# A change to a kernel

A Trainium2 kernel in raw Bass. Each change is traced through the code before it is run; then its result is given, and at the end why.

## The inputs

From the reference program:

~~~python
kernel_name = 'mk_flamingo_gated_d2_seqx_r4_119c44'
~~~

The reference program's inputs, by name, type and shape:

~~~text
x: float32 [4, 512, 256]
ctx_1024: float32 [4, 1601, 256]
g_xattn: float32 [2]
g_ffn: float32 [2]
L0_xattn_Wq_c: float32 [256, 256]
L0_xattn_bq_c: float32 [256]
L0_xattn_Wk_s: float32 [256, 256]
L0_xattn_bk_s: float32 [256]
L0_xattn_Wv_s: float32 [256, 256]
L0_xattn_bv_s: float32 [256]
L0_xattn_Wq_s: float32 [256, 256]
L0_xattn_bq_s: float32 [256]
L0_xattn_Wk_c: float32 [256, 256]
L0_xattn_bk_c: float32 [256]
L0_xattn_Wv_c: float32 [256, 256]
L0_xattn_bv_c: float32 [256]
L0_xattn_Wg: float32 [256, 512]
L0_xattn_bg: float32 [256]
L0_ffn_router_w: float32 [256, 8]
L0_ffn_up_w: float32 [8, 256, 1024]
L0_ffn_down_w: float32 [8, 1024, 256]
L1_xattn_Wq: float32 [256, 256]
L1_xattn_bq: float32 [256]
L1_xattn_Wk: float32 [256, 256]
L1_xattn_bk: float32 [256]
L1_xattn_Wv: float32 [256, 256]
L1_xattn_bv: float32 [256]
L1_xattn_Wo: float32 [256, 256]
L1_xattn_bo: float32 [256]
L1_ffn_gate_w: float32 [256, 8]
L1_ffn_gate_b: float32 [8]
L1_ffn_w1: float32 [8, 256, 1024]
L1_ffn_b1: float32 [8, 1024]
L1_ffn_w2: float32 [8, 1024, 256]
L1_ffn_b2: float32 [8, 256]
~~~

## The kernel

This version passes the check below. Parts that the changes do not touch are left out, as marked.

~~~python
from contextlib import ExitStack
import numpy as np
import concourse.bass as bass
from concourse import mybir
F32 = mybir.dt.float32
F16 = mybir.dt.float16
I32 = mybir.dt.int32
F32R = mybir.dt.float32r
ALU = mybir.AluOpType
ACT = mybir.ActivationFunctionType
AX = mybir.AxisListType
P = 128
BATCH, TOK, D = 4, 512, 256
CTX = 1601
KD = D // P
TT = TOK // P
NT = BATCH * TT
CHUNKS = 4
CW = 2 * -(-CTX // (2 * CHUNKS))
CTXP = CHUNKS * CW
CLAST = CTX - (CHUNKS - 1) * CW
CT = -(-CTX // P)
CTX_C, CTX_R = 2 * KD, -(-CT // TT)
SLOTS = TT + 2
CREM = CTX - (CT - 1) * P
E, H = 8, 1024
HT = H // P
TOP = (4, 2)
EPS = 1e-5
SCALE = 1.0 / float(np.sqrt(np.float32(D)))
BLOCK = 256
BT = BLOCK // P
NB = BATCH * TOK // BLOCK
M = NB * BT
SPARE = BATCH * TOK
ROWS = SPARE + BLOCK
ROW = D + E
STAGE = 1024
NSTAGE = 3
_COLS = [
# ... lines 41 to 45 left out
COL = {}
# ... lines 47 to 50 left out
NCOL = _at
PAIRED = COL["bk_s"][0], COL["router1"][1]
def f32(ap):
    return ap.bitcast(F32)
class Queue:
    def __init__(self, sem):
        self.sem, self.steps, self.count = sem, [], 0
    def do(self, step, after=()):
        need = {}
        for sem, value in after:
            if value > need.get(sem.name, (None, 0))[1]:
                need[sem.name] = (sem, value)
        self.steps.append((step, list(need.values())))
        self.count += 1
        return (self.sem, self.count)
    def plain(self, step):
        self.steps.append(("plain", step))
    def only_if(self, register, above):
        self.steps.append(("if", register, above, self.count))
    def end_ifs(self):
        self.steps.append(("end", self.count))
    def last(self):
        return (self.sem, self.count)
    def emit(self, engine):
        self.at, self.registers = 0, {}
        self._emit(engine, {}, 0)
# ... lines 77 to 104 left out
class Loads:
    def __init__(self):
        self.steps, self.total = [], {}
    def do(self, dst, src, sem, after=()):
        self.total[sem.name] = self.total.get(sem.name, 0) + 16
        self.steps.append((dst, src, sem, list(after)))
        return (sem, self.total[sem.name])
    def emit(self, engine):
        passed = {}
        for dst, src, sem, after in self.steps:
            for s, value in after:
                if passed.get(s.name, 0) < value:
                    engine.wait_ge(s, value)
                    passed[s.name] = value
            engine.dma_start(dst, src).then_inc(sem, 16)
class Buf:
    def __init__(self, *aps):
        self.aps = aps
        self.ready, self.free = [], []
    @property
    def hi(self):
        return self.aps[0]
    @property
    def lo(self):
        return self.aps[1]
    @property
    def ap(self):
        return self.aps[0]
class Ring:
    def __init__(self, bufs):
        self.bufs, self.n = bufs, 0
    def take(self):
        b = self.bufs[self.n % len(self.bufs)]
        self.n += 1
        return b
def build(nc, t, out):
    ctx = ExitStack()
    with ctx:
        def sem(name):
            return ctx.enter_context(nc.semaphore(name))
        pe, act, dve, pool = (Queue(sem(f"{n}_steps")) for n in ("pe", "act", "dve", "pool"))
        loads = Loads()
        engines = (pe, act, dve, pool)
        def sb(name, shape, dtype=F32, stack=ctx):
            return stack.enter_context(nc.sbuf_tensor(name, shape, dtype))
        def pair(name, shape, stack=ctx):
            hi, lo = sb(name + "_hi", shape, F32R, stack), sb(name + "_lo", shape, F32R, stack)
            whole = tuple(slice(None) for _ in shape)
            return Buf(hi[whole], lo[whole])
        ps = ctx.enter_context(nc.psum_tensor("banks", [P, 8, 512], F32))
        small = sb("small", [P, NCOL])
# ... lines 156 to 162 left out
        before, ones, places, tiles_m = (half[:, i * P:i * P + n] for i, n in enumerate((P, P, P, M)))
        xn = Buf(sb("xn", [P, TT, ROW])[:, :, :])
        turned = pair("turned", [P, KD, TOK])
        chosen = sb("chosen", [P, NT, E], F16)
        earlier = sb("earlier", [P, NT + 1, E], F16)
        lists = sb("lists", [P, E * M])
        shared = [sb(f"onehot{i}", [P, E * P], F16) for i in range(2)]
        onehot = Ring([Buf(s[:, :].rearrange("p (e q) -> p e q", e=E)) for s in shared])
        pairwise = shared[0][:, :].bitcast(F32)
        above, same = (pairwise[:, i * TT * E * E:(i + 1) * TT * E * E].rearrange("p (t a b) -> p t a b", t=TT, a=E)
# ... lines 173 to 186 left out
            def __init__(self, name):
                self.stats = sb(name + "_stats", [P, TT, 6])
                self.moments = sb(name + "_moments", [P, TT, 2])
                self.rstd = sb(name + "_rstd", [P, TT])
                self.free = []
# ... lines 192 to 196 left out
        s_acc = [sem(f"residual_out{i}") for i in range(2)]
        slots = Ring([Buf(stage[:, i, :]) for i in range(NSTAGE)])
        for i, s in enumerate(slots.bufs):
            s.sem = sem(f"stage{i}_in")
        def col(name, i=None, n=1):
            a, b = COL[name]
            return small[:, a:b] if i is None else small[:, a + i:a + i + n]
        ident = col("ident")
        t_small = loads.do(small[:, :], t["small"], s_small)
        rows_d = [nc.dram_tensor(f"rows{i}", (ROWS, ROW), F32, kind="Internal").ap() for i in range(2)]
        acc_d = [nc.dram_tensor("residual0", (ROWS, D), F32, kind="Internal").ap(), out]
        t_half, t_b2 = (s_half, 16), (s_b2, 16)
        def later_loads():
            loads.do(half[:, :], t["half"], s_half)
            loads.do(b2[:, :], t["b2"], s_b2)
            zeros = f32(turned.hi).rearrange("p k t -> p (k t)")[:, 0:BT * ROW].rearrange("p (t d) -> p t d", t=BT)
            t_zero = dve.do(lambda e: e.memset(zeros, 0.0))
            for i in range(2):
                for d, w, q in ((rows_d[i], ROW, s_rows[i]), (acc_d[i], D, s_acc[i])):
                    turned.free.append(loads.do(d[SPARE:ROWS, :].rearrange("(t p) d -> p t d", p=P), zeros[:, :, 0:w],
                                                q, [t_zero]))
        t_mh = pool.do(lambda e: e.memset(minus_half[:, :], -0.5))
# ... lines 219 to 224 left out
        small_p.ready = [t_sp]
        def pcol(name, i, n):
            a = COL[name][0] - PAIRED[0] + i
            return small_p.hi[:, a:a + n], small_p.lo[:, a:a + n]
        def fetch(src, n):
            slot = slots.take()
            slot.ready = [loads.do(slot.ap[:, :n], src, slot.sem, slot.free)]
            return slot, n
        def convert(piece, hi, lo, after, first=dve, second=pool):
            slot, n = piece
            view = slot.ap[:, :n]
            if len(hi.shape) == 3:
                view = view.rearrange("p (a b) -> p a b", a=hi.shape[1])
            copy = (lambda e: e.activation(hi, view, ACT.Copy)) if first is act else (lambda e: e.tensor_copy(hi, view))
            made = first.do(copy, [*slot.ready, *after])
            made = second.do(lambda e: e.tensor_tensor(lo, view, f32(hi), ALU.subtract), [made, *after])
            slot.free = [made]
            return made
        def bring(src, n, hi, lo, after, first=dve, second=pool):
            return convert(fetch(src, n), hi, lo, after, first, second)
        def three(e, dst, lhs, rhs, first, last):
            for n, (a, b) in enumerate(((lhs[0], rhs[0]), (lhs[0], rhs[1]), (lhs[1], rhs[0]))):
                mm = e.matmul(dst, a, b, start=first and n == 0, stop=last and n == 2, skip_group_check=True)
            return mm
        def split(src, hi, lo, after, bias=None):
            if bias is None:
                a = act.do(lambda e: e.activation(hi, src, ACT.Copy), after)
                return dve.do(lambda e: e.tensor_tensor(lo, src, f32(hi), ALU.subtract), [a, *after])
            a = act.do(lambda e: e.activation(hi, src, ACT.Identity, bias=bias), after)
            return dve.do(lambda e: e.scalar_tensor_tensor(lo, src, bias, f32(hi), ALU.add, ALU.subtract), [a, *after])
        def norm_measure(nb, x, ready):
            for i in range(TT):
                v = dve.do(lambda e, i=i: e.bn_stats(nb.stats[:, i, :], x.ap[:, i, :]), [*ready, *nb.free])
            for i in range(TT):
                v = dve.do(lambda e, i=i: e.bn_aggr(nb.moments[:, i, :], nb.stats[:, i, :]), [v])
            v = dve.do(lambda e: e.tensor_scalar(nb.rstd[:, :], nb.moments[:, :, 1], EPS, None, ALU.add), [v])
            nb.ready = [pool.do(lambda e: e.tensor_tensor(nb.rstd[:, :], nb.rstd[:, :], minus_half[:, :], ALU.pow), [v, t_mh])]
        def norm_apply(nb, x):
            for i in range(TT):
                v1 = dve.do(lambda e, i=i: e.tensor_scalar(xn.ap[:, i, 0:D], x.ap[:, i, :], nb.moments[:, i, 0:1],
                                                           nb.rstd[:, i:i + 1], ALU.subtract, ALU.mult),
                            [*nb.ready, *x.ready, *xn.free])
            xn.ready, xn.free, nb.free = [v1], [], [v1]
        def norm_turn(dst, banks):
            made = []
            for k in range(KD):
                bank = banks.take()
                def turn(e, k=k, bank=bank):
                    for i in range(TT):
                        mm = e.transpose(bank.ap[:, i * P:(i + 1) * P], xn.ap[:, i, k * P:(k + 1) * P], ident)
                    return mm
                m = pe.do(turn, [*xn.ready, *bank.free])
                bank.free = [split(bank.ap, dst.hi[:, k, :], dst.lo[:, k, :], [m, *dst.free])]
                made += bank.free
            xn.free = [m]
            dst.ready, dst.free = made, []
        def barrier():
            return [q.last() for q in engines]
        class Operands:
            def __init__(self, layer, free):
                n = f"a{layer}_"
                self.layer, self.stack = layer, ExitStack()
                self.weights = pair(n + "weights", [P, t[f"aw{layer}"].shape[1]], self.stack)
                self.ctx_c = pair(n + "ctx_cols", [P, KD, CTXP], self.stack)
                self.ctx_r = pair(n + "ctx_rows", [P, CT, D], self.stack)
                for b in (self.weights, self.ctx_c, self.ctx_r):
                    b.free = list(free)
                self.w_ready = {}
                self.first = dve if layer == 0 else act
            def fetch_weights(self, i, first=None, second=pool):
                a, b = i * STAGE, (i + 1) * STAGE
                w, piece = self.weights, fetch(t[f"aw{self.layer}"][:, i * STAGE:(i + 1) * STAGE], STAGE)
                def rest():
                    self.w_ready[i] = [convert(piece, w.hi[:, a:b], w.lo[:, a:b], w.free, first or self.first, second)]
                return rest
            def load_weights(self, i, first=None, second=pool):
                self.fetch_weights(i, first, second)()
            def context(self, b, first=None, other=pool):
                c_, r_, first = self.ctx_c, self.ctx_r, first or self.first
                def some_cols(k, h, second):
                    half = CTXP // 2
                    c = slice(h * half, (h + 1) * half)
                    piece = fetch(t["ctx_cols"][b, :, k, c], half)
                    def rest():
                        ready = convert(piece, c_.hi[:, k, c], c_.lo[:, k, c], c_.free, first, second)
                        c_.ready = [*c_.ready, ready] if (k, h) != (0, 0) else [ready]
                    return rest
                def some_rows(a, second):
                    m = min(TT, CT - a)
                    piece = fetch(t["ctx_rows"][b, :, a:a + m, :], m * D)
                    def rest():
                        ready = convert(piece, r_.hi[:, a:a + m, :], r_.lo[:, a:a + m, :], r_.free, first, second)
                        r_.ready = [*r_.ready, ready] if a else [ready]
                    return rest
                return ([lambda k=k, h=h: some_cols(k, h, (pool, other)[h]) for k in range(KD) for h in range(2)]
                        + [lambda a=a: some_rows(a, (pool, other)[a // TT % 2]) for a in range(0, CT, TT)])
        def attention(layer, ops, start, x_d, x_there):
            st = ExitStack()
            two_way = layer == 0
            n = f"a{layer}_"
            gate_col = tanh_g[:, 2 * 0 + layer:2 * 0 + layer + 1]
            weights, ctx_c, ctx_r, w_ready = ops.weights, ops.ctx_c, ops.ctx_r, ops.w_ready
            xl = pair(n + "xl", [P, KD, TOK], st)
            y = None if two_way else pair(n + "y", [P, KD, TOK], st)
            s0, s1, s3, s4 = (pair(n + f"cols{i}", [P, KD, TOK], st) for i in range(4))
            s2 = turned
            probs = Ring([Buf(sb(n + f"probs{i}", [P, CTXP], F32, st)[:, :]) for i in range(2)])
            pt = Ring([pair(n + f"probs_t{i}", [P, TOK], st) for i in range(3)])
            pt_tail = pair(n + "probs_t_tail", [P, P], st)
            mixed = Ring([Buf(sb(n + f"mixed{i}", [P, D], F32, st)[:, :]) for i in range(2)])
            work = Buf(sb(n + "work", [P, KD, TOK], F32, st)[:, :, :])
            pc = Buf(sb(n + "pc", [P, TT, TOK], F32, st)[:, :, :]) if two_way else None
            xs_ = [Buf(sb(n + f"x{i}", [P, TT, D], F32, st)[:, :, :]) for i in range(2 if two_way else 3)]
            rrow = work.ap[0:1, 0, :]
            rcol = Buf(sb(n + "rcol", [P, TT], F32, st)[:, :])
            NS = 4
            cells = [[Buf(sb(n + f"cell{i}_{j}", [P, 2], F32, st)[:, :]) for j in range(NS)] for i in range(4)]
            top, nbias, sums, rinv = (Ring(c) for c in cells)
            everything = [xl, s0, s1, s3, s4, *xs_, work, rcol, *probs.bufs, *pt.bufs, pt_tail, *mixed.bufs]
            everything += [b for c in cells for b in c] + ([pc] if two_way else [y])
            for b in everything:
                b.free = list(start)
            s2.free = [*s2.free, *start]
            bank = [Buf(ps[:, i, :]) for i in range(8)]
            for b in bank:
                b.free = list(start)
            banks = Ring(bank[4:7])
            mix_bank = bank[7]
            score_banks = bank[:4]
            def wt(i, k, a=0, n=P):
                o = (i * KD + k) * D + a
                return weights.hi[:, o:o + n], weights.lo[:, o:o + n]
            def start_loads(number):
                for _ in range(number):
                    if to_load:
                        to_load.pop(0)()()
            def load_sel(b, which):
                s4.ready = [bring(t["ctx_picked"][b, which], KD * TOK, s4.hi, s4.lo, s4.free)]
            def project(w, src, dst, bias, ready=None):
                made = []
                for m in range(KD):
                    bk = banks.take()
                    def mms(e, m=m, bk=bk):
                        for k in range(KD):
                            mm = three(e, bk.ap, wt(w, k, m * P), (src.hi[:, k, :], src.lo[:, k, :]), k == 0, k == KD - 1)
                        return mm
                    p = pe.do(mms, [*w_ready[w // 2], *src.ready, *bk.free])
                    bk.free = [split(bk.ap, dst.hi[:, m, :], dst.lo[:, m, :], [p, *dst.free], bias and bias(m))]
                    made += bk.free
                src.free = [p]
                dst.ready, dst.free = made, []
                return p
            def query_bias(q, name):
                bk = banks.take()
                def mms(e):
                    for k in range(KD):
                        mm = three(e, bk.ap[0:1, :], pcol(name, k, 1), (q.hi[:, k, :], q.lo[:, k, :]), k == 0, k == KD - 1)
                    return mm
                p = pe.do(mms, [*small_p.ready, *q.ready, *bk.free])
                a = act.do(lambda e: e.activation(rrow, bk.ap[0:1, :], ACT.Copy), [p, *work.free])
                bk.free = [a]
                bk2 = banks.take()
                def turn(e):
                    for i in range(TT):
                        mm = e.transpose(bk2.ap[:, i:i + 1], rrow[:, i * P:(i + 1) * P], ident[0:1, 0:1])
                    return mm
                p2 = pe.do(turn, [a, *bk2.free])
                work.free = [p2]
                v = dve.do(lambda e: e.tensor_copy(rcol.ap, bk2.ap[:, 0:TT]), [p2, *rcol.free])
                bk2.free = [v]
                rcol.ready, rcol.free = [v], []
                return p
            class Tile:
                pass
            def scores(i, g):
                o = Tile()
                sb_free = [z for bk in score_banks for z in bk.free]
                def mms(e):
                    for c in range(CHUNKS):
                        for k in range(KD):
                            mm = three(e, ps[:, c, 0:CW], (g.hi[:, k, i * P:(i + 1) * P], g.lo[:, k, i * P:(i + 1) * P]),
                                       (ctx_c.hi[:, k, c * CW:(c + 1) * CW], ctx_c.lo[:, k, c * CW:(c + 1) * CW]),
                                       k == 0, k == KD - 1)
                    return mm
                p = pe.do(mms, [*g.ready, *ctx_c.ready, *sb_free])
                mx, nb, sm, ri = top.take(), nbias.take(), sums.take(), rinv.take()
                o.p, o.rinv = probs.take(), ri
                v = dve.do(lambda e: e.tensor_reduce(mx.ap[:, 0:1], ps[:, 0:CHUNKS, 0:CW], AX.XY, ALU.max), [p, *mx.free])
                r = rcol.ap[:, i:i + 1]
                v2 = dve.do(lambda e: e.tensor_tensor(mx.ap[:, 1:2], mx.ap[:, 0:1], r, ALU.add), [v, *rcol.ready])
                v3 = dve.do(lambda e: e.tensor_scalar(nb.ap[:, 0:1], r, mx.ap[:, 1:2], SCALE, ALU.subtract, ALU.mult),
                            [v2, *nb.free])
                rcol.free = [v3]
                o.peak, o.softmax = v, (i, mx, nb, sm, v3)
                o.scored = p
                return o
            def softmax(o):
                i, mx, nb, sm, v3 = o.softmax
                full = (CHUNKS - 1) * CW
                a1 = act.do(lambda e: e.activation(o.p.ap[:, 0:full].rearrange("p (c w) -> p c w", w=CW),
                                                   ps[:, 0:CHUNKS - 1, 0:CW], ACT.Exp, bias=nb.ap[:, 0:1], scale=SCALE,
                                                   accum_out=sm.ap[:, 0:1]), [v3, *o.p.free, *sm.free])
                a2 = act.do(lambda e: e.activation(o.p.ap[:, full:CTX], ps[:, CHUNKS - 1, 0:CLAST], ACT.Exp,
                                                   bias=nb.ap[:, 0:1], scale=SCALE, accum_out=sm.ap[:, 1:2]), [v3])
                mx.free, nb.free, sm.ready = [v3], [a2], [a2]
                o.sums = sm
                for bk in score_banks:
                    bk.free = [o.peak, a2]
                o.p.ready = [a1, a2]
            groups = [list(range(a, min(a + TT, CT))) for a in range(0, CT, TT)]
            def turn_probs(o):
                o.turned = []
                for kts in groups:
                    bk, dst = banks.take(), pt_tail if kts[-1] == CT - 1 else pt.take()
                    w = CREM if kts[-1] == CT - 1 else P
                    def mms(e, kts=kts, bk=bk, w=w):
                        for j, kt in enumerate(kts):
                            mm = e.transpose(bk.ap[0:w, j * P:(j + 1) * P], o.p.ap[:, kt * P:kt * P + w], ident)
                        return mm
                    p = pe.do(mms, [*o.p.ready, *bk.free])
                    c = len(kts) * P
                    s = split(bk.ap[0:w, 0:c], dst.hi[0:w, 0:c], dst.lo[0:w, 0:c], [p, *dst.free])
                    bk.free, dst.ready, dst.free = [s], [s], []
                    o.turned.append((kts, dst, w, dst.ready))
                o.p.free = [p]
            def mix(o):
                for kts, dst, w, ready in o.turned:
                    def mms(e, kts=kts, dst=dst, w=w):
                        for j, kt in enumerate(kts):
                            c = slice(j * P, (j + 1) * P)
                            mm = three(e, mix_bank.ap[:, 0:D], (dst.hi[0:w, c], dst.lo[0:w, c]),
                                       (ctx_r.hi[0:w, kt, :], ctx_r.lo[0:w, kt, :]), kt == 0, kt == CT - 1)
                        return mm
                    p = pe.do(mms, [*ready, *ctx_r.ready, *mix_bank.free])
                    dst.free = [p]
                sm, ri = o.sums, o.rinv
                v = dve.do(lambda e: e.tensor_tensor(ri.ap[:, 1:2], sm.ap[:, 0:1], sm.ap[:, 1:2], ALU.add), [*sm.ready, *ri.free])
                ri.ready = [dve.do(lambda e: e.reciprocal(ri.ap[:, 0:1], ri.ap[:, 1:2]), [v])]
                sm.free = [v]
                o.mixed = mixed.take()
                a = act.do(lambda e: e.activation(o.mixed.ap, mix_bank.ap[:, 0:D], ACT.Copy, scale=o.rinv.ap[:, 0:1]),
                           [p, *o.rinv.ready, *o.mixed.free])
                mix_bank.free = [a]
                o.rinv.free = [a]
                o.mixed.ready = [a]
                o.multiplied = p
            def turn_mixed(i, o, dst):
                bk = banks.take()
                def mms(e):
                    for k in range(KD):
                        mm = e.transpose(bk.ap[:, k * P:(k + 1) * P], o.mixed.ap[:, k * P:(k + 1) * P], ident)
                    return mm
                p = pe.do(mms, [*o.mixed.ready, *bk.free])
                c = slice(i * P, (i + 1) * P)
                s = split(bk.ap[:, 0:KD * P].rearrange("p (k q) -> p k q", k=KD), dst.hi[:, :, c], dst.lo[:, :, c],
                          [p, *(dst.free if i == 0 else [])])
                bk.free, o.mixed.free = [s], [p]
                dst.ready = [s]
            def attend(g, dst, fill):
                tiles = []
                for i in range(TT + 2):
                    if 1 <= i <= TT:
                        turn_probs(tiles[i - 1])
                    if i < TT:
                        tiles.append(scores(i, g))
                        ctx_c.free = g.free = [tiles[i].scored]
                    if i >= 2:
                        turn_mixed(i - 2, tiles[i - 2], dst)
                    if i < TT:
                        softmax(tiles[i])
                    fill(i)
                    if 1 <= i <= TT:
                        mix(tiles[i - 1])
                        ctx_r.free = [tiles[i - 1].multiplied]
                dst.free = []
            def load_x(b):
                xb = xs_[b % len(xs_)]
                src = x_d[b * TOK:(b + 1) * TOK, :].rearrange("(t p) d -> p t d", p=P)
                xb.ready, xb.free = [loads.do(xb.ap, src, s_x[b % len(xs_)], [*xb.free, *x_there])], []
                return xb
            if two_way:
                WQ, WK, WV, WQS, WKC, WVC, WG = range(7)
                names = ("bq_c", "bk_s", "bv_s")
            else:
                WQ, WK, WV, WO = range(4)
# ... lines 510 to 512 left out
            def project_queries(b):
                project(WQ, xls[b % 2], s0, lambda m: col(names[0], m))
            def project_keys(b):
                project(WK, s0, gs[b % 2], None)
                s0.free = [query_bias(s0, names[1])]
# ... lines 518 to 537 left out
            for b in range(BATCH):
                more = b + 1 < BATCH
                def back_keys():
                    project(WKC, xl, s3, lambda m: col("bk_c", m))
                    made = []
                    for h in range(2):
                        bk = banks.take()
                        def mms(e, h=h, bk=bk):
                            for j in range(2):
                                c = slice((2 * h + j) * P, (2 * h + j + 1) * P)
                                for k in range(KD):
                                    mm = three(e, bk.ap[:, j * D:(j + 1) * D], (xl.hi[:, k, c], xl.lo[:, k, c]),
                                               wt(WVC, k, 0, D), k == 0 and j == 0, k == KD - 1)
                            return mm
                        p = pe.do(mms, [*w_ready[WVC // 2], *xl.ready, *bk.free])
                        bk.free = [split(bk.ap, s0.hi[:, h, :], s0.lo[:, h, :], [p, *s0.free])]
                        made += bk.free
                    s0.ready, s0.free, xl.free = made, [], [p]
                def back_queries():
                    project(WQS, s4, s1, lambda m: col("bq_s", m))
# ... lines 558 to 561 left out
                if more:
                    def next_x(b=b):
                        nonlocal x_next
                        x_next = load_x(b + 1)
                    fills[TT - 1 if two_way else 0].append(next_x)
                    fills[TT].append(lambda: norm_measure(norm_in, x_next, x_next.ready))
                    fills[TT + 1].append(lambda: norm_apply(norm_in, x_next))
                    if not two_way:
                        to_load += ops.context(b + 1)
# ... lines 571 to 578 left out
                if two_way:
                    for which in range(2):
# ... lines 581 to 585 left out
                        for i in range(TT):
                            bk = score_banks[i]
                            def mms(e, i=i, bk=bk):
                                c = slice(i * P, (i + 1) * P)
                                for k in range(KD):
                                    mm = three(e, bk.ap, (s1.hi[:, k, c], s1.lo[:, k, c]),
                                               (s3.hi[:, k, :], s3.lo[:, k, :]), k == 0, k == KD - 1)
                                return mm
                            p = pe.do(mms, [*s1.ready, *s3.ready, *bk.free])
                            mx, nb, sm, ri = top.take(), nbias.take(), sums.take(), rinv.take()
                            pr = probs.take()
                            v = dve.do(lambda e, bk=bk, mx=mx: e.tensor_reduce(mx.ap[:, 0:1], bk.ap, AX.X, ALU.max),
                                       [p, *mx.free])
# ... lines 599 to 622 left out
                    project(WV, s2, s1, lambda m: col(names[2], m))
                    acc = score_banks[0:KD]
                    turned_pc = []
                    def turn_pc(j):
                        bk, dst = banks.take(), pt.take()
                        def mms(e):
                            for i in range(TT):
                                mm = e.transpose(bk.ap[:, i * P:(i + 1) * P], pc.ap[:, i, j * P:(j + 1) * P], ident)
                            return mm
                        p = pe.do(mms, [*pc.ready, *bk.free])
                        s = split(bk.ap, dst.hi, dst.lo, [p, *dst.free])
                        bk.free, dst.ready = [s], [s]
                        turned_pc.append((dst, p))
                    turn_pc(0)
                    turn_pc(1)
                    for j in range(TT):
                        dst = turned_pc[j][0]
                        def mms(e, j=j, dst=dst):
                            for m in range(KD):
                                o = (j % 2) * D + m * P
                                mm = three(e, acc[m].ap, (s0.hi[:, j // 2, o:o + P], s0.lo[:, j // 2, o:o + P]),
                                           (dst.hi, dst.lo), j == 0, j == TT - 1)
                            return mm
                        p = pe.do(mms, [*dst.ready, *s0.ready, *[z for q in acc for z in q.free]])
                        dst.free = [p]
                        if j + 2 < TT:
# ... lines 649 to 663 left out
                    made = []
                    gate_banks = [banks.take() for _ in range(KD)]
                    for src, f0 in ((s1, 0), (s3, KD)):
                        for m in range(KD):
                            bk = gate_banks[m]
                            def mms(e, m=m, bk=bk, src=src, f0=f0):
                                for k in range(KD):
                                    o = (WG * KD + f0 + k) * D + m * P
                                    mm = three(e, bk.ap, (weights.hi[:, o:o + P], weights.lo[:, o:o + P]),
                                               (src.hi[:, k, :], src.lo[:, k, :]), f0 + k == 0, f0 + k == 2 * KD - 1)
                                return mm
                            p = pe.do(mms, [*w_ready[WG // 2], *src.ready, *(bk.free if f0 == 0 else [])])
                            if f0:
                                a = act.do(lambda e, m=m, bk=bk: e.activation(work.ap[:, m, :], bk.ap, ACT.Tanh,
                                                                              bias=half_bg[:, m:m + 1], scale=0.5),
                                           [p, *work.free, t_bg])
                                bk.free = [a]
                                made.append(a)
                    t_gate = p
                    v = dve.do(lambda e: e.scalar_tensor_tensor(diff, work.ap, 1.0, diff, ALU.add, ALU.mult),
# ... lines 684 to 693 left out
                    for h in range(2):
                        bk = banks.take()
                        def turn(e, h=h, bk=bk):
                            for j in range(2):
                                c = slice((2 * h + j) * P, (2 * h + j + 1) * P)
                                for k in range(KD):
                                    o = j * D + k * P
                                    mm = e.transpose(bk.ap[:, o:o + P], work.ap[:, k, c], ident)
                            return mm
                        p = pe.do(turn, [*work.ready, *bk.free])
                        xs = xb.ap[:, 2 * h:2 * h + 2, :].rearrange("p t d -> p (t d)")
                        v = dve.do(lambda e, bk=bk, xs=xs: e.scalar_tensor_tensor(xs, bk.ap, gate_col, xs, ALU.mult, ALU.add),
# ... lines 706 to 711 left out
                else:
# ... lines 713 to 715 left out
                    for m in range(KD):
                        bk = banks.take()
                        def mms(e, m=m, bk=bk):
                            for k in range(KD):
                                mm = three(e, bk.ap, wt(WV, k, m * P), (s2.hi[:, k, :], s2.lo[:, k, :]), k == 0, k == KD - 1)
                            return mm
                        p = pe.do(mms, [*w_ready[WV // 2], *s2.ready, *bk.free])
                        v = dve.do(lambda e, m=m, bk=bk, xl_b=xl_b: e.scalar_tensor_tensor(
                            work.ap[:, m, :], bk.ap, col(names[2], m), f32(xl_b.hi)[:, m, :], ALU.add, ALU.add),
                            [p, *work.free])
                        bk.free = [v]
                        v = dve.do(lambda e, m=m, xl_b=xl_b: e.tensor_tensor(work.ap[:, m, :], work.ap[:, m, :],
                                                                             f32(xl_b.lo)[:, m, :], ALU.add), [v])
                        made.append(split(work.ap[:, m, :], y.hi[:, m, :], y.lo[:, m, :], [v, *y.free]))
                    s2.free = [p]
                    xl_b.free = [*xl_b.free, v]
# ... lines 732 to 737 left out
                    def output(xb=xb):
                        for h in range(2):
                            bk = banks.take()
                            def mms(e, h=h, bk=bk):
                                for j in range(2):
                                    c = slice((2 * h + j) * P, (2 * h + j + 1) * P)
                                    for k in range(KD):
                                        mm = three(e, bk.ap[:, j * D:(j + 1) * D], (y.hi[:, k, c], y.lo[:, k, c]),
                                                   wt(WO, k, 0, D), k == 0 and j == 0, k == KD - 1)
                                return mm
                            p = pe.do(mms, [*w_ready[WO // 2], *y.ready, *bk.free])
                            xs = xb.ap[:, 2 * h:2 * h + 2, :].rearrange("p t d -> p (t d)")
                            v = dve.do(lambda e, bk=bk, xs=xs: e.scalar_tensor_tensor(xs, bk.ap, gate_col, xs, ALU.mult,
# ... lines 751 to 765 left out
                if more:
                    for i in range(2):
                        fills[i].append(lambda: start_loads(1))
                    for i, piece in enumerate(pieces):
                        fills[i].append(piece)
                    xb = x_next
            if not two_way:
                pieces.pop(0)()
            core_done = barrier()
            st.close()
            ops.stack.close()
            return core_done, pieces, bank, banks
        routed = []
        def route(layer, b, xb, banks):
# ... lines 780 to 782 left out
            def find_logits():
                norm_turn(turned, banks)
                bk = banks.take()
                def mms(e):
                    for k in range(KD):
                        mm = three(e, bk.ap[0:E, :], pcol(f"router{layer}", k * E, E),
                                   (turned.hi[:, k, :], turned.lo[:, k, :]), k == 0, k == KD - 1)
                    return mm
                p = pe.do(mms, [*small_p.ready, *turned.ready, *bk.free])
                turned.free = [p]
                s["logits"] = act.do(lambda e: e.activation(logits_row, bk.ap[0:E, :], ACT.Copy), [p, *routed])
                bk.free = [s["logits"]]
            def choose():
                bk = banks.take()
                def turn(e):
                    for i in range(TT):
                        mm = e.transpose(bk.ap[:, i * E:(i + 1) * E], logits_row[:, i * P:(i + 1) * P], ident[0:E, 0:E])
                    return mm
                p = pe.do(turn, [s["logits"], *bk.free])
                lg = bk.ap[:, 0:TT * E].rearrange("p (t e) -> p t e", e=E)
                if layer == 0:
# ... lines 804 to 828 left out
            def weigh():
# ... lines 830 to 839 left out
                if layer == 0:
                    send_residual()
                bk = banks.take()
                def mms(e):
                    i = b * TT
                    e.matmul(bk.ap[:, 0:TT * E], before, chosen[:, i:i + TT, :].rearrange("p t e -> p (t e)"), start=True,
                             stop=False, skip_group_check=True)
                    return e.matmul(bk.ap[:, 0:TT * E], ones, earlier[:, i:i + TT, :].rearrange("p t e -> p (t e)"),
                                    start=False, stop=True, skip_group_check=True)
                p = pe.do(mms, [s["earlier"], t_half, *bk.free])
                v = dve.do(lambda e: e.scalar_tensor_tensor(place[:, :], bk.ap[:, 0:TT * E], 1.0,
                                                            ch.rearrange("p t e -> p (t e)"), ALU.add, ALU.mult), [p, *routed])
# ... lines 852 to 866 left out
            def send_residual():
                dst = acc_d[layer][b * TOK:(b + 1) * TOK, :].rearrange("(t p) d -> p t d", p=P)
                xb.free = [loads.do(dst, xb.ap, s_acc[layer], xb.ready)]
            def turn_weights():
                bk = banks.take()
                def turn(e):
                    for i in range(TT):
                        mm = e.transpose(bk.ap[0:E, i * P:(i + 1) * P], xn.ap[:, i, D:ROW], ident)
                    return mm
                p = pe.do(turn, [s["weights"], *bk.free])
                xn.free.append(p)
                s["turned"] = act.do(lambda e: e.activation(logits_row, bk.ap[0:E, :], ACT.Copy), [p, *routed])
                bk.free = [s["turned"]]
            def add_biases():
                for h in range(2):
                    bk = banks.take()
                    def mms(e, h=h, bk=bk):
                        for j in range(2):
                            c = slice((2 * h + j) * P, (2 * h + j + 1) * P)
                            mm = e.matmul(bk.ap[:, j * D:(j + 1) * D], logits_row[:, c], b2[:, :],
                                          start=j == 0, stop=True, skip_group_check=True)
                        return mm
                    p = pe.do(mms, [s["turned"], t_b2, *bk.free])
                    xs = xb.ap[:, 2 * h:2 * h + 2, :].rearrange("p t d -> p (t d)")
                    v = dve.do(lambda e, bk=bk, xs=xs: e.tensor_tensor(xs, xs, bk.ap, ALU.add), [p, *xb.ready])
# ... lines 892 to 894 left out
            def mark(i):
                oh = onehot.take()
                oh.ready = [dve.do(lambda e: e.tensor_tensor(
                    oh.ap, places.unsqueeze(1).to_broadcast([P, E, P]),
                    part_h[:, i, :].unsqueeze(2).to_broadcast([P, E, P]), ALU.is_equal), [s["part"], *xb.ready, *oh.free])]
                s[i] = oh
            def put(i):
                oh, bk = s[i], banks.take()
                def mms(e):
                    for x_ in range(E):
                        mm = e.matmul(bk.ap[:, x_ * M:(x_ + 1) * M], oh.ap[:, x_, :], tokens_at[:, i, x_, :],
                                      start=x_ == 0, stop=x_ == E - 1, skip_group_check=True)
                    return mm
                p = pe.do(mms, [s["at"], *oh.ready, *bk.free])
                before_ = [s["listed"]] if "listed" in s else routed
                if b == 0 and i == 0:
# ... lines 911 to 917 left out
            def weigh_and_place():
                weigh()
                if layer == 1:
                    turn_weights()
                mark(0)
            def put_first():
                if layer == 1:
                    add_biases()
                put(0)
                mark(1)
            def put_second():
                put(1)
                mark(2)
                mark(3)
            def put_rest():
                put(2)
                put(3)
            assert TT == 4
            return [find_logits, choose, weigh_and_place, put_first, put_second, put_rest]
        def finish_lists(banks):
            bk = banks.take()
            p = pe.do(lambda e: e.matmul(bk.ap[:, 0:E], ones, earlier[:, NT, :], start=True, stop=True,
                                         skip_group_check=True), [*routed, *bk.free])
            c = dve.do(lambda e: e.tensor_copy(counts_i[:, :], bk.ap[0:1, 0:E]), [p, *routed])
            bk.free = [c]
            spare = col("spare").unsqueeze(1).to_broadcast([P, E * NB, BT])
            ls = lists[:, :].rearrange("p (a t) -> p a t", t=BT)
            t_ = place3.rearrange("p (a t) -> p a t", t=BT)
            v = dve.do(lambda e: e.scalar_tensor_tensor(t_, ls, 0.0, spare, ALU.is_equal, ALU.mult), [*routed])
            v = dve.do(lambda e: e.scalar_tensor_tensor(list_i[:, :], lists[:, :], -1.0, place3, ALU.add, ALU.add), [v])
            return [v], [c]
        def experts(layer, start, pieces, bank, banks, prefetch):
            st = ExitStack()
            n = f"m{layer}_"
# ... lines 952 to 969 left out
            def free_memory(*bufs):
                for b in bufs:
                    b.free = list(start)
            free_memory(*ups, *downs)
            def fetch_expert(e_, piece):
                h = HT // 2
                if piece < KD:
                    return fetch(up_d[e_].rearrange("(k p) f -> p k f", p=P)[:, piece, :], H)
                a = (piece - KD) * h
                return fetch(down_d[e_].rearrange("(f p) d -> p f d", p=P)[:, a:a + h, :], h * D)
            def convert_expert(e_, piece, fetched, first=dve, second=dve):
                u, d, h = ups[e_ % 2], downs[e_ % 2], HT // 2
                if piece < KD:
                    u.ready = [convert(fetched, u.hi[:, piece, :], u.lo[:, piece, :], u.free, first, pool)]
                else:
                    a = (piece - KD) * h
                    d.ready = [convert(fetched, d.hi[:, a:a + h, :], d.lo[:, a:a + h, :], d.free, first, second)]
# ... lines 987 to 1005 left out
            def counters(e, r):
                for key in ("adds", "others0", "others1"):
                    r[key] = e.alloc_register(n + key)
                    e.reg_mov(r[key], 0)
            pool.plain(counters)
            def others_in(i):
                def step(e):
                    e.wait_ge(others[i].sem, e.snap(pool.registers[f"others{i}"]))
                    e.wait_ge(pool.sem, before_step)
                    return e.nop()
                before_step = pool.count
                return pool.do(step)
            def gather_done(e_, j):
                g = others[j % 2] if j else firsts[e_ % 2]
                g.ready = [others_in(j % 2) if j else (g.sem, g.count)]
                return g
# ... lines 1022 to 1024 left out
                def step(e):
                    for i in range(BT):
                        e.indirect_dma_start(out=g.ap[:, i, :], out_offset=None, in_=rows_d[layer],
                                             in_offset=bass.IndirectOffsetOnAxis(ap=rows[i], axis=0)).then_inc(g.sem, 16)
                    if j:
                        r = pool.registers[f"others{j % 2}"]
                        e.reg_add(r, r, 16 * BT)
                    e.wait_ge(pool.sem, before_step)
                    return e.nop()
# ... lines 1034 to 1040 left out
            def add_done():
                def step(e):
                    e.wait_ge(s_add, e.snap(pool.registers["adds"]))
                    e.wait_ge(pool.sem, before_step)
                    return e.nop()
                before_step = pool.count
                return pool.do(step)
            def add():
                def step(e):
                    for i in range(BT):
                        e.indirect_dma_start(out=acc_d[layer], out_offset=bass.IndirectOffsetOnAxis(ap=i_out.ap[:, i:i + 1], axis=0),
                                             in_=y.ap[:, i, :], in_offset=None, compute_op=ALU.add).then_inc(s_add, 16)
                    e.reg_add(pool.registers["adds"], pool.registers["adds"], 16 * BT)
                    e.wait_ge(pool.sem, before_step)
                    return e.nop()
                before_step = pool.count
                pool.do(step, [acc_ready, *y.ready, *i_out.ready])
            def now_is_before():
                w_prev.ready = [dve.do(lambda e: e.tensor_copy(w_prev.ap, w_now.ap), [*w_prev.free, *w_now.ready])]
                i_prev.ready = [dve.do(lambda e: e.tensor_copy(i_prev.ap, i_now.ap), [*i_prev.free, *i_now.ready])]
# ... lines 1061 to 1067 left out
                def turn(e):
                    for i in range(BT):
                        for k in range(KD):
                            c = k * BLOCK + i * P
                            mm = e.transpose(x_bank.ap[:, c:c + P], g.ap[:, i, k * P:(k + 1) * P], ident)
                    return mm
# ... lines 1074 to 1082 left out
                def mms(e):
                    for k in range(KD):
                        mm = three(e, dst, (u.hi[:, k, fs], u.lo[:, k, fs]), (xt.hi[:, k, :], xt.lo[:, k, :]),
                                   k == 0, k == KD - 1)
                    return mm
# ... lines 1088 to 1094 left out
            def down(e_, f):
                d, hb = downs[e_ % 2], hidden[f]
                def mms(e):
                    for i in range(BT):
                        mm = three(e, y_bank.ap[:, i * D:(i + 1) * D], (hb.hi[:, i * P:(i + 1) * P], hb.lo[:, i * P:(i + 1) * P]),
                                   (d.hi[:, f, :], d.lo[:, f, :]), f == 0 and i == 0, f == HT - 1)
                    return mm
                p = pe.do(mms, [*d.ready, *hb.ready, *y_bank.free])
                hb.free = d.free = y_bank.ready = [p]
            def block_out():
                for i in range(BT):
                    a = act.do(lambda e, i=i: e.activation(y.ap[:, i, :], y_bank.ap[:, i * D:(i + 1) * D], ACT.Copy,
                                                           scale=w_prev.ap[:, i:i + 1]),
                               [*y_bank.ready, *w_prev.ready, *y.free])
                v = dve.do(lambda e: e.tensor_copy(i_out.ap, i_prev.ap), [*i_prev.ready, *y.free])
                y_bank.free, w_prev.free, i_prev.free, y.ready, i_out.ready = [a], [a], [v], [a], [v]
# ... lines 1111 to 1115 left out
            def get_counts(e, r):
                for sem_, value in counts_ready:
                    e.wait_ge(sem_, value)
                for e_ in range(E):
                    r[e_] = e.snap(e.value_load(counts_i[0:1, e_:e_ + 1], min_val=0, max_val=BATCH * TOK))
# ... lines 1121 to 1188 left out
        def _(e):
            loads.emit(e)
            e.wait_ge(*done)
        @block.tensor
        def _(e):
            pe.emit(e)
        @block.scalar
        def _(e):
            act.emit(e)
        @block.vector
        def _(e):
            dve.emit(e)
        @block.gpsimd
        def _(e):
            pool.emit(e)
def columns(w):
    a, b = w.shape
    return w.reshape(a // P, P, b).transpose(1, 0, 2).reshape(P, -1)
def kernel(**inputs):
# ... lines 1208 to 1235 left out
    def vec(v):
        return v.reshape(-1, P).T
    def rows_of(v):
        return np.broadcast_to(v.reshape(1, -1), (P, v.size))
# ... lines 1240 to 1251 left out
    a["half"] = np.concatenate([np.triu(np.ones((P, P)), 1), np.ones((P, P)), np.tile(np.arange(P), (P, 1)),
                                np.tile(np.arange(M), (P, 1))], axis=1).astype(np.float16)
    nc = _bacc.Bacc("TRN2", target_bir_lowering=False, num_devices=1)
    arrays, handles = {}, {}
    for name, v in a.items():
        v = np.ascontiguousarray(v)
        arrays[f"in_{name}"] = v
        handles[name] = nc.dram_tensor(f"in_{name}", v.shape, mybir.dt.from_np(v.dtype), kind="ExternalInput").ap()
    out = nc.dram_tensor("out_x", (ROWS, D), F32, kind="ExternalOutput").ap()
# ... lines 1261 to 1264 left out
~~~

## The check

Each version is built for the chip and then run in the instruction-level simulator with its race detector on. The run must end, and the outputs must be finite and agree with the reference within bounds. A version can fail by a data race, a semaphore race, a deadlock, NaN or inf, wrong values, a read of memory that it has not written, or a refusal by the build. The simulator fills memory that was never written with NaN and refuses most reads of bytes that still belong to an earlier tile. The race detector takes semaphore waits and drains, with what follows from them, as order. Queue order serves between TensorE's matmuls and transposes, except in the row-tile case below; on another engine it does not order a compute instruction's write after an earlier compute instruction's read, whatever the distance. It also counts as data races, when nothing orders them, two engines on one PSUM bank and 32-partition quadrant, reads included; two matmuls from different row tiles of one tiling mode into one bank and quadrant; and two Pool instructions in which different Q7 cores both read or both write the same 16 partitions, the cores being counted from each operand's start partition. A wait on an engine's compute instruction covers its earlier compute instructions. Most reads of SBUF or PSUM bytes last written under another tensor's name are refused, padding included.

## Change 1, to the kernel above

~~~diff
--- before.py
+++ after.py
@@ -349,7 +349,9 @@
             for b in bank:
                 b.free = list(start)
             banks = Ring(bank[4:7])
-            mix_bank = bank[7]
+            mix_bank, tail_bank = bank[7], Buf(ps[:, 7, D:D + P])
+            assert CT % TT == 1
+            tail_bank.free = list(start)
             score_banks = bank[:4]
             def wt(i, k, a=0, n=P):
                 o = (i * KD + k) * D + a
@@ -435,8 +437,8 @@
             def turn_probs(o):
                 o.turned = []
                 for kts in groups:
-                    bk, dst = banks.take(), pt_tail if kts[-1] == CT - 1 else pt.take()
-                    w = CREM if kts[-1] == CT - 1 else P
+                    tail = kts[-1] == CT - 1
+                    bk, dst, w = (tail_bank, pt_tail, CREM) if tail else (banks.take(), pt.take(), P)
                     def mms(e, kts=kts, bk=bk, w=w):
                         for j, kt in enumerate(kts):
                             mm = e.transpose(bk.ap[0:w, j * P:(j + 1) * P], o.p.ap[:, kt * P:kt * P + w], ident)
@@ -455,7 +457,7 @@
                             mm = three(e, mix_bank.ap[:, 0:D], (dst.hi[0:w, c], dst.lo[0:w, c]),
                                        (ctx_r.hi[0:w, kt, :], ctx_r.lo[0:w, kt, :]), kt == 0, kt == CT - 1)
                         return mm
-                    p = pe.do(mms, [*ready, *ctx_r.ready, *mix_bank.free])
+                    p = pe.do(mms, [*ready, *ctx_r.ready, *mix_bank.free, *tail_bank.free])
                     dst.free = [p]
                 sm, ri = o.sums, o.rinv
                 v = dve.do(lambda e: e.tensor_tensor(ri.ap[:, 1:2], sm.ap[:, 0:1], sm.ap[:, 1:2], ALU.add), [*sm.ready, *ri.free])
~~~

### Trace

1. The hunks, in order.
- Hunk 1: `tail_bank = Buf(ps[:, 7, D:D + P])`, columns 256 to 383 of PSUM bank 7, the bank of `mix_bank`, which uses columns 0 to 255; an assert on `CT % TT`; `tail_bank.free = list(start)`.
- Hunk 2: in `turn_probs`, the last group transposes into `tail_bank` instead of `banks.take()`; the ring of banks 4 to 6 advances three times per tile, not four.
- Hunk 3: every matmul step in `mix` also waits on `tail_bank.free`.

2. Numbers. CT = ceil(1601/128) = 13, TT = 4, so 13 % 4 = 1 and the assert holds. `groups` = [0..3], [4..7], [8..11], [12]. CREM = 1601 − 1536 = 65. The tail transpose writes `bk.ap[0:65, 0:128]`: bank 7, columns 256 to 383, partitions 0 to 64, quadrants 0 to 2. It is fp32, inside one bank, and starts at partition 0. `split` reads exactly those bytes, with `c` = 128, under the same tensor name `banks`. Shape, legality and first write are settled.

3. Who touches bank 7. TensorE: the tail transpose and the `mix` matmuls into `mix_bank.ap[:, 0:D]`. ScalarE: the `Copy` in `split` of the tail, and the scaled `Copy` of `mix_bank.ap[:, 0:D]` into `o.mixed.ap`, on all four quadrants. VectorE: the subtract in `split`. The Trainium skill, PSUM — Partial Sum Buffer, states that two engines on one bank and quadrant collide even at disjoint columns, so each pair needs a wait.

4. Order of tracing in `attend`. i=0: scores(0), softmax(0). i=1: turn_probs(0), scores(1), softmax(1), mix(0). i=2: turn_probs(1), scores(2), turn_mixed(0), softmax(2), mix(1). i=4: turn_probs(3), turn_mixed(2), mix(3). i=5: turn_mixed(3).

5. Do the `mix` matmuls meet the split of the tail? `turn_probs` sets `bk.free = [s]`, with `s` the VectorE subtract, which waited on the ScalarE copy `a`. With hunk 3, the kt = 0 step of mix(0) waits on that `s`, so both readers are finished before TensorE writes columns 0 to 255. The added `*tail_bank.free` closes this pair.

6. Do the written-bits of the accumulation survive? On TensorE the order is tail transpose(0), the thirteen kt steps of mix(0), tail transpose(1). Matmuls complete in program order, `start` is set at kt = 0 and clears the bits of bank 7, and no transpose falls inside the group. The sum is intact.

7. Does tail transpose(1) meet ScalarE's read of mix(0)? The read is `a = act.do(... mix_bank.ap[:, 0:D] ...)`, recorded in `mix_bank.free = [a]`. The transpose waits on `[*o.p.ready, *bk.free]`. It does not wait on `mix_bank.free`. The candidates for an indirect order:
- `o.p.ready` = a1, a2 of softmax(1), traced at i=1 before mix(0), so earlier on ScalarE than the read.
- `tail_bank.free` = the split of tail(0), earlier still.
- Waits that earlier TensorE steps passed: the three full groups of turn_probs(1) wait on the `free` of the ring banks. Those were last set by splits in turn_probs(0) or by pieces in `fill(1)`, all traced before mix(0).

8. Can the ring carry a later wait? Between mix(0) and the tail of turn_probs(1), ScalarE gets only the splits of groups 0 to 2 of tile 1, which do follow the read in its queue. `banks = Ring(bank[4:7])` has three entries, so the three takes land on three different banks and no transpose among them waits on one of these splits. In the unchanged code the fourth take reused the bank of group 0 and waited on its split; the tail now takes nothing from the ring. The `dst.free` waits sit on the splits, not on TensorE. So nothing orders the TensorE write to quadrants 0 to 2 of bank 7 against the ScalarE read of the same bank and quadrants.

9. Later trips. At i=3, tail transpose(2) waits on softmax(2), traced before mix(1); the ring waits come from turn_probs(1), turn_mixed(0) and `fill(2)`, also before mix(1). At i=4 the same holds against mix(2). Across batches the first tail waits on a softmax traced after mix(3), which covers that read. The gap stands three times per `attend`.

10. Remaining places. No deadlock: mix waits on a split whose transpose is earlier on TensorE. The shifted ring phase is harmless, since every take waits on its bank's `free`. The VectorE subtract of tail(1) waits on a ScalarE copy behind the read of mix(0). No SBUF or PSUM space is added. `_emit` and the filling of `fills` are partly left out; the verdict rests on the printed waits.

11. Weighing. The one fault is the unordered pair of steps 7 and 8, a missing wait on every schedule, first met in layer 0, batch 0, at i=2. It should be reported as a PSUM bank conflict on bank 7 before any output is compared.

Verdict before the run: it fails with a data race (chance of passing: 7 in 100).

### Result

The version failed with a data race.

~~~text
PsumBankConflict: PSUM bank conflict (core 0): Activation READ(banks) and the earlier PE WRITE(banks) both use PSUM bank 7, partitions 0-31, and nothing orders them: the earlier instruction is PE instruction #191 and engine Activation is only synchronized with PE instructions through #178.
Prior Instruction I-598 :  PE Matmult out=[dt.float32@banks_set+3840:[[4096, 65], [1, 128]]] in=[dt.float32@small_set+474:[[602, 128], [1, 128]], dt.float32@a0_probs1_set+1536:[[1608, 128], [1, 65]]] start_tensor_calc=True stop_tensor_calc=True is_transpose=True tile_size=(128, 128) tile_position=(0, 0)  update:S[pe_steps]++1
Current Instruction I-20276 : ACT Activation wait:S[dve_steps]>=48 out=[dt.float32@a0_mixed0_set:[[256, 128], [1, 256]]] in=[dt.float32@banks_set+3584:[[4096, 128], [1, 256]], 0, dt.float32@a0_cell3_0_set:[[2, 128], [1, 1]], 0] func=ActivationFunctionType.Copy  update:S[act_steps]++1
~~~

## Trying a fix

Steps 7 and 8 found this fault. PE instruction #191 writes `banks_set+3840` from `a0_probs1_set+1536`: the tail of tile 1. The Activation reads `banks_set+3584` into `a0_mixed0_set`: mix(0). The tail transpose lacks `mix_bank.free`.

~~~diff
--- before.py
+++ after.py
@@ -444,5 +444,5 @@
                             mm = e.transpose(bk.ap[0:w, j * P:(j + 1) * P], o.p.ap[:, kt * P:kt * P + w], ident)
                         return mm
-                    p = pe.do(mms, [*o.p.ready, *bk.free])
+                    p = pe.do(mms, [*o.p.ready, *bk.free, *(mix_bank.free if tail else [])])
                     c = len(kts) * P
                     s = split(bk.ap[0:w, 0:c], dst.hi[0:w, 0:c], dst.lo[0:w, 0:c], [p, *dst.free])
~~~

The tail transpose now waits for the last scaled `Copy` out of bank 7, in every `attend` and both layers. That copy depends only on TensorE and VectorE steps traced earlier, so the wait closes no cycle. The opposite direction already has its wait on `tail_bank.free`. No memory or step count changes. The remaining risk is a user of bank 7 in a left-out line or a second fault hidden behind the first. Chance of passing: 94 in 100.

The patched version passed the check.

The run confirms that one wait on `mix_bank.free` orders the pair and that no second fault was hidden; the patched version was not run on a chip. The patch cures the fault and keeps the change whole. The forecast's "depends only on TensorE and VectorE steps" is false: through `sm.ready`, `[a2]`, the copy also depends on ScalarE, and through `ctx_r.ready` its matmuls depend on Pool. Those steps are traced earlier too, so the wait still closes no cycle.

## Why change 1 failed

The deciding rule comes from the check and from the Trainium skill, PSUM — Partial Sum Buffer: two engines on one bank and quadrant need a wait, even at disjoint columns. In the original kernel's printed attention code TensorE wrote bank 7 only in `mix`, behind `mix_bank.free`.

A chip would be harmed whenever the two overlap: that page reports status 1004 and mostly wrong data for the reader (not run).

The trace in hindsight. Steps 7 and 8 decided it, and both hold. The message confirms the pair, the layer and the tile. Steps 7 and 9 leaned on the partly left-out filling of `fills` and on `_emit`; the result shows that no piece there orders the pair at i=2. The patched version adds the wait to every tail transpose and passed. The gaps at i=3 and i=4 in step 9 were closed by the same line, so no run showed them alone.

To carry over. When a change places a second buffer in spare columns of a PSUM bank already in use, list every engine that touches the bank. For each two engines whose accesses share a quadrant, check that waits, direct or indirect, order them in both directions. Here the new writer also had to be ordered after the reader of the old columns from the previous loop trip.
